# A change to a kernel

A Trainium2 kernel in Tile for eight cores. Each change is traced through the code before it is run; then its result is given, and at the end why.

## The inputs

From the reference program:

~~~python
kernel_name = 'mk_macaron_d1_jaxref_r8_7ffc76'
~~~

The reference program's inputs, by name, type and shape, before any split over the cores:

~~~text
L0_attn_up_x: bfloat16 [4, 1024, 128]
L0_attn_W_up: bfloat16 [128, 256]
L0_attn_b_up: bfloat16 [256]
L0_attn_conv_w: bfloat16 [128, 3]
L0_attn_conv_b: bfloat16 [128]
L0_attn_W_delta: bfloat16 [128, 128]
L0_attn_b_delta: bfloat16 [128]
L0_attn_W_B: bfloat16 [128, 64]
L0_attn_b_B: bfloat16 [64]
L0_attn_W_C: bfloat16 [128, 64]
L0_attn_b_C: bfloat16 [64]
L0_attn_A_log: bfloat16 [128, 64]
L0_attn_D_skip: bfloat16 [128]
L0_attn_W_down: bfloat16 [128, 128]
L0_attn_b_down: bfloat16 [128]
L0_ffn_gate_w: bfloat16 [64, 128]
L0_ffn_gate_bias: bfloat16 [64]
L0_ffn_Wg: bfloat16 [64, 88, 128]
L0_ffn_Wu: bfloat16 [64, 88, 128]
L0_ffn_Wd: bfloat16 [64, 128, 88]
L0_ffn_Sg: bfloat16 [176, 128]
L0_ffn_Su: bfloat16 [176, 128]
L0_ffn_Sd: bfloat16 [128, 176]
~~~

## The kernel

This version passes the check below.

~~~python
import heapq
import concourse.bass as bass
from concourse import mybir
from concourse.libnrt import PhysicalAddress
from concourse.masks import make_identity
from concourse.replica_groups import get_dma_mask_from_physical, logical_to_physical_core_id
F32 = mybir.dt.float32
BF = mybir.dt.bfloat16
HF = mybir.dt.float16
AF = mybir.ActivationFunctionType
OP = mybir.AluOpType
AX = mybir.AxisListType
PSUM = bass.MemoryType.PSUM
POOL = mybir.EngineType.Pool
GROUPS = [list(range(8))]
P = 128
def input_shard_spec():
    return {
        "L0_attn_up_x": (("core_a", "core_b"), None, None),
        "L0_attn_W_delta": (None, "hbm"),
        "L0_attn_b_delta": ("hbm",),
        "L0_attn_A_log": ("hbm", None),
        "L0_attn_D_skip": ("hbm",),
    }
def peer(arm, rank):
    mine = arm.pa
    pa = PhysicalAddress.from_phys(logical_to_physical_core_id(arm.logical - arm.logical % 8 + rank))
    mask = 0xFFFF if pa.phys == mine.phys else get_dma_mask_from_physical(mine.phys, pa.phys)
    return dict(pid=pa.pnc, routing_id=pa.rid, dma_engine_mask=mask)
class Op:
    __slots__ = ("eng", "cost", "fn", "deps", "after", "prio", "table", "need", "frees", "lat", "opt", "early",
                 "state", "end", "seq", "pick", "t0", "gate")
    def __init__(self, eng, cost, fn, deps, after, prio, table, need, frees, lat, opt, early, gate, seq):
        self.gate = gate
        self.eng, self.cost, self.fn = (eng, cost, fn) if isinstance(eng, tuple) else ((eng,), (cost,), fn)
        self.deps, self.after, self.prio, self.table = deps, after, prio, table
        self.need, self.frees, self.lat, self.opt, self.early = need, frees, lat, opt, early
        self.state, self.end, self.seq, self.pick = 0, None, seq, None
LENS = (256, 512, 256)
F1 = [(0, 1.0), (20, 1.0), (60, 2.0)]
F2 = [(110, 3.0), (190, 2.0), (300, 1.0)]
GP = [(50, 3.0), (80, 6.0), (180, 6.0)]
PREP = [-90, 0, 60]
LOW, HIGH, MOVE, AHEAD, RT, WT = 2, (3, 7), 6, 12, 40, 1.5
STEP = 25.0
PIECES = [(sum(LENS[:q]), L, sum(LENS[:q]) // 256) for q, L in enumerate(LENS)]
NQ = len(PIECES)
class Planner:
    HOP = 85
    def __init__(self, caps):
        self.ops, self.free = [], dict(caps)
    def add(self, eng, cost, fn, deps=(), after=(), prio=0.0, table=None, need=(), frees=(), lat=0, opt=None, early=0, gate=0):
        op = Op(eng, cost, fn, [d for d in deps if d is not None], [d for d in after if d is not None], prio, table,
                need, frees, lat, opt, early, gate, len(self.ops))
        self.ops.append(op)
        return op
    def ready(self, op, t):
        if op.gate and self.mode != "exp":
            return False
        if t < op.early:
            return False
        for d in op.deps:
            if d.state != 2 or d.end + d.lat + self.HOP > t:
                return False
        for d in op.after:
            if d.state == 0:
                return False
        if op.opt is not None and op.opt.state == 1:
            return False
        if op.opt is not None and op.opt.state == 2 and op.opt.end + self.HOP > t:
            return False
        for tag in op.need:
            if self.free[tag] < op.need.count(tag):
                return False
        return True
    def plan(self):
        engines = ("pe", "act", "dve", "pool", "sp")
        idle_at = dict.fromkeys(engines, 0.0)
        waiting = {e: [o for o in self.ops if e in o.eng] for e in engines}
        for e in engines:
            waiting[e].sort(key=lambda o: (o.prio, o.seq))
        running, order = [], []
        table = None
        self.mode = "ffn"
        gates = [o for o in self.ops if o.gate]
        cap, act_free, pend = self.free["dA"], 0.0, 0
        t, left = 0.0, len([o for o in self.ops if o.pick != "opt"])
        optional = set(id(o.opt) for o in self.ops if o.opt is not None)
        left = len(self.ops) - len(optional)
        stuck = 0
        while left:
            while running and running[0][0] <= t:
                _, _, op = heapq.heappop(running)
                op.state = 2
                for tag in op.frees:
                    self.free[tag] += 1
            while gates and gates[0].state:
                gates.pop(0)
            can = False
            if gates:
                m, self.mode = self.mode, "exp"
                can = self.ready(gates[0], t) or (self.free["dA"] > 0 and all(d.state == 2 for d in gates[0].deps))
                self.mode = m
            held = cap - self.free["dA"]
            full = gates and cap - self.free["dA"] >= HIGH[1 if gates[0].gate > 1 else 0]
            if self.mode == "exp" and (not can or full):
                self.mode = "ffn"
            elif self.mode == "ffn" and can and (held <= LOW or t - max(act_free, idle_at["act"]) > 700):
                self.mode = "exp"
            for e in engines:
                if idle_at[e] > t:
                    continue
                best, key = None, None
                looked = 0
                for op in waiting[e]:
                    if op.state:
                        continue
                    looked += 1
                    if looked > 260:
                        break
                    if not self.ready(op, t):
                        continue
                    k = op.prio
                    if e == "dve" and len(op.eng) > 1:
                        k += MOVE
                    if e == "act":
                        if id(op) in optional:
                            k += 1000
                        if op.table is not None and op.table != table:
                            k += 12
                            if self.mode == "exp" and op.table != "exp" and op.prio > -25:
                                continue
                    if best is None or k < key:
                        best, key = op, k
                    if key is not None and op.prio > key + 14:
                        break
                if best is None:
                    continue
                i = best.eng.index(e)
                cost = best.cost[i] if isinstance(best.cost, tuple) else best.cost
                if best.opt is not None:
                    if best.opt.state == 2:
                        cost -= 265
                    else:
                        best.opt.state = 3
                if e == "act" and best.table is not None and best.table != table:
                    table = best.table
                    cost += 1290
                best.state, best.pick, best.t0 = 1, e, t
                for tag in best.need:
                    self.free[tag] -= 1
                best.end = t + cost
                idle_at[e] = best.end
                if e == "act" and id(best) not in optional:
                    act_free = best.end
                heapq.heappush(running, (best.end, best.seq, best))
                order.append((t, best.seq, best))
                waiting[e] = [o for o in waiting[e] if o.state == 0]
                if id(best) not in optional:
                    left -= 1
            if not running and left:
                stuck += 1
                assert stuck < 4000, [(o.eng, o.prio, o.seq, o.need) for o in self.ops if o.state == 0][:12]
            t += STEP
        self.makespan = t
        return [o for _, _, o in order]
def kernel(tc, ins, outs):
    nc = tc.nc
    I = {k.replace("L0_", ""): v for k, v in ins.items()}
    out = outs[0]
    h_sp = nc.sync.partition_id() % 2
    h_ve = nc.vector.partition_id() % 2
    with tc.tile_pool(name="const", bufs=1) as cp, tc.tile_pool(name="work", bufs=1) as wp, \
            tc.tile_pool(name="ps", bufs=1, space=PSUM) as pp:
        xin = cp.tile([P, 8, 128], BF, name="xin")
        x = I["attn_up_x"]
        nc.sync.dma_start(xin[:], x[0, :, :].rearrange("(j p) h -> p j h", p=P))
        alog = cp.tile([64, 64], BF, name="alog")
        nc.scalar.dma_start(alog[:], I["attn_A_log"][:, :])
        gw = cp.tile([64, 128], BF, name="gw")
        nc.sync.dma_start(gw[:], I["ffn_gate_w"][:, :])
        gbias = cp.tile([P, 64], BF, name="gbias")
        nc.scalar.dma_start(gbias[:], I["ffn_gate_bias"][:].rearrange("(o e) -> o e", o=1).broadcast_to([P, 64]))
        wnat = {nm: wp.tile([P, 44, 128], BF, name="nat" + nm, tag="big", bufs=3) for nm in ("Wg", "Wu")}
        for c0, c1 in ((0, 8), (8, 24), (24, 44)):
            for nm in ("Wg", "Wu"):
                nc.sync.dma_start(
                    wnat[nm][:, c0:c1, :],
                    I["ffn_" + nm][:, :, :].flatten().rearrange("(p c h) -> p c h", p=P, h=128)[:, c0:c1, :])
        wdn = wp.tile([P, 64, 88], BF, name="natWd", tag="big", bufs=3)
        nc.sync.dma_start(wdn[:], I["ffn_Wd"][:, :, :].rearrange("e h i -> h e i"))
        snat = {}
        for nm in ("Sg", "Su"):
            t = cp.tile([88, 2, 128], BF, name="nat" + nm)
            nc.sync.dma_start(t[:], I["ffn_" + nm][:, :].rearrange("(p c) h -> p c h", c=2))
            snat[nm] = t
        sdn = cp.tile([P, 176], BF, name="natSd")
        nc.sync.dma_start(sdn[:], I["ffn_Sd"][:, :])
        wup = cp.tile([P, 192], BF, name="wup")
        wdl = cp.tile([P, 2, 64], BF, name="wdl")
        wB = cp.tile([P, 2, 64], BF, name="wB")
        wC = cp.tile([P, 2, 64], BF, name="wC")
        wdown = cp.tile([P, 128], BF, name="wdown")
        cols = cp.tile([P, 10], BF, name="cols")
        ident = cp.tile([P, P], BF, name="ident")
        make_identity(nc, ident[:])
        identf = cp.tile([P, P], F32, name="identf")
        nc.vector.tensor_copy(identf[:], ident[:])
        negh = cp.tile([P, 4], F32, name="negh")
        nc.gpsimd.memset(negh[:], -0.5)
        mone = cp.tile([P, 1], F32, name="mone")
        nc.gpsimd.memset(mone[:], -1.0)
        identh = cp.tile([P, P], HF, name="identh")
        nc.vector.tensor_copy(identh[:], ident[:])
        nc.gpsimd.memset(cols[:], 0.0)
        hst = cp.tile([P, 32], F32, name="hst")
        zbig = cp.tile([P, 126], BF, name="zbig")
        selb = cp.tile([64, 64, 64], BF, name="selb")
        colf = cp.tile([P, 10], F32, name="colf")
        cvd = cp.tile([P, 3, 128], BF, name="cvd")
        dskip = cp.tile([64, 64], BF, name="dskip")
        Am = cp.tile([P, 32], F32, name="Am")
        def col(v):
            return v.rearrange("(p o) -> p o", o=1)
        W_up, b_up = I["attn_W_up"], I["attn_b_up"]
        q = nc.sync
        for part, hh in ((0, h_sp), (64, 1 - h_sp)):
            rows = slice(part, part + 64)
            src = bass.ds(hh * 64, 64)
            q.dma_start(wup[:, rows], W_up[:, src])
            q.dma_start(wdl[rows, 0, :], I["attn_W_delta"][src, :])
            q.dma_start(wB[rows, 0, :], I["attn_W_B"][src, :])
            q.dma_start(wC[rows, 0, :], I["attn_W_C"][src, :])
            q.dma_start(wdown[rows, :], I["attn_W_down"][src, :])
            q.dma_start(cols[rows, 0:1], col(b_up[src]))
            q.dma_start(cols[rows, 1:2], col(I["attn_conv_b"][src]))
            q.dma_start(cols[rows, 2:5], I["attn_conv_w"][src, :])
            q.dma_start(cols[rows, 5:6], col(I["attn_b_delta"][:]))
            q.dma_start(cols[rows, 6:7], col(I["attn_b_B"][:]))
            q.dma_start(cols[rows, 7:8], col(I["attn_b_C"][:]))
        q.dma_start(wup[:, 128:192], W_up[:, bass.ds(128 + h_sp * 64, 64)])
        q.dma_start(cols[0:64, 8:9], col(b_up[bass.ds(128 + h_sp * 64, 64)]))
        q.dma_start(cols[0:64, 9:10], col(I["attn_D_skip"][:]))
        bdown = cp.tile([P, 128], BF, name="bdown")
        q.dma_start(bdown[:], I["attn_b_down"][:].rearrange("(o e) -> o e", o=1).broadcast_to([P, 128]))
        wgu = cp.tile([P, 44, 2, 128], BF, name="wgu")
        wdT = cp.tile([P, 44, 128], BF, name="wdT")
        sguT = cp.tile([P, 2, 2, 88], BF, name="sguT")
        sdT = cp.tile([88, 2, 128], BF, name="sdT")
        gwT = cp.tile([P, 64], F32, name="gwT")
        res = cp.tile([P, 4, 128], F32, name="res")
        dxd = [nc.dram_tensor("dxd%d" % i, [64, PIECES[i][1]], HF) for i in range(NQ)]
        NA = 16
        pl = Planner({"gu": 4, "d": 2, "o": 1, "y": 1, "sg": 4, "us": 2, "ac": NA, "a2": 6,
                      "dxb": 3, "dA": 8, "bt": 4, "ht": 3, "yt": 4})
        add = pl.add
        def ps(shape, dt, tag, bufs):
            return pp.tile(shape, dt, name="ps_" + tag, tag=tag, bufs=bufs)
        def dtile(shape, dt=F32):
            return ps(shape, dt, "d", 2)
        def mm(out, lhsT, rhs, start=True, stop=True):
            return nc.tensor.matmul(out, lhsT, rhs, start=start, stop=stop)
        def copy(e, out, in_):
            if e == "act":
                nc.scalar.activation(out, in_, AF.Copy)
            else:
                nc.vector.tensor_copy(out, in_)
        def mul(e, out, a, b):
            (nc.gpsimd if e == "pool" else nc.vector).tensor_tensor(out, a, b, OP.mult)
        T = {}
        def f_pa(e):
            T["pa"] = dtile([P, 32])
            for dd in range(2):
                mm(T["pa"][dd * 64 : dd * 64 + 64, :], alog[:],
                   ident[0:64, 0:64].rearrange("p (j t) -> p t j", t=2)[:, dd, :])
        o = add("pe", 150, f_pa, prio=-5, need=("d",), early=3500)
        o = add("act", 200, lambda e: nc.scalar.activation(Am[:], T["pa"][:], AF.Exp), [o], prio=-50, table="exp",
                frees=("d",))
        op_A = add("pool", 120, lambda e: nc.gpsimd.tensor_tensor(
            Am[:], Am[:], mone[:].broadcast_to([P, 32]), OP.mult), [o], prio=-4)
        def f_gw(e):
            T["gw"] = dtile([P, 64], BF)
            nc.tensor.transpose(T["gw"][:], gw[:], ident[0:64, 0:64])
        o = add("pe", 60, f_gw, prio=-5, need=("d",), early=3500)
        op_gw = add("dve", 131, lambda e: nc.vector.tensor_copy(gwT[:], T["gw"][:]), [o], prio=-5, frees=("d",))
        def f_late1(e):
            nc.gpsimd.memset(zbig[:], 0.0)
            nc.gpsimd.memset(zbig[0:64, 62:63], 1.0)
            nc.gpsimd.memset(zbig[64:128, 63:64], 1.0)
            nc.gpsimd.tensor_copy(selb[:], ident[0:64, 0:64].unsqueeze(2).broadcast_to([64, 64, 64]))
        op_sel = add("pool", 3750, f_late1, prio=20, early=8600)
        def f_late2(e):
            nc.gpsimd.tensor_copy(colf[:], cols[:])
            for w in (wdl, wB, wC):
                nc.gpsimd.tensor_copy(w[:, 1, :], w[:, 0, :])
            for k in range(3):
                nc.gpsimd.tensor_tensor(
                    cvd[:, k, :], ident[:], colf[:, 2 + k : 3 + k].broadcast_to([P, 128]), OP.mult)
            nc.gpsimd.tensor_tensor(
                dskip[:], ident[0:64, 0:64], colf[0:64, 9:10].broadcast_to([64, 64]), OP.mult)
        op_small = add("pool", 2000, f_late2, prio=20, early=34500)
        def norm(q, src, J, deps, prio):
            st = cp.tile([P, J, 6], F32, name="st" + q)
            mv = cp.tile([P, J, 2], F32, name="mv" + q)
            rs = cp.tile([P, J], F32, name="rs" + q)
            xn = cp.tile([P, J, 128], F32, name="xn%d" % J)
            def f1(e):
                for j in range(J):
                    nc.vector.bn_stats(st[:, j, :], src[:, j, :])
                for j in range(J):
                    nc.vector.bn_aggr(mv[:, j, :], st[:, j, :])
                nc.vector.tensor_scalar_add(rs[:], mv[:, :, 1], 1e-5)
            def f3(e):
                for j in range(J):
                    nc.vector.tensor_scalar(
                        xn[:, j, :], src[:, j, :], mv[:, j, 0:1], rs[:, j : j + 1], OP.subtract, OP.mult)
            o = add("dve", 350 + 280 * J, f1, deps, prio=prio)
            o = add("pool", 330 + 170 * J, lambda e: nc.gpsimd.tensor_tensor(rs[:], rs[:], negh[:, 0:J], OP.pow), [o],
                    prio=prio)
            o = add("dve", 60 + 256 * J, f3, [o], prio=prio)
            key = "pst" + q
            def f4(e):
                T[key] = dtile([P, J, 128])
                for j in range(J):
                    nc.tensor.transpose(T[key][:, j, :], xn[:, j, :], identf[:])
            o = add("pe", 270 * J, f4, [o], prio=prio, need=("d",))
            return o, (lambda: T[key][:].rearrange("p a b -> p (a b)"))
        def norm_T(q, src, J, deps, prio):
            o, pst = norm(q, src, J, deps, prio)
            xT = cp.tile([P, J * 128], HF, name="xT" + q)
            xTf = cp.tile([P, J * 128], F32, name="xTf%d" % J)
            o1 = add("dve", 90 + 130 * J, lambda e: nc.vector.tensor_copy(xTf[:], pst()), [o], prio=prio)
            o2 = add("act", 120 + 100 * J, lambda e: nc.scalar.activation(xT[:], pst(), AF.Copy), [o1], prio=prio,
                     frees=("d",))
            return xT, xTf, o2
        def scores(q, xTf, J, deps, prio):
            sc = cp.tile([P, J, 64], F32, name="sc" + q)
            key = "pl" + q
            def f(e):
                T[key] = dtile([P, J, 64])
                for j in range(J):
                    mm(T[key][:, j, :], xTf[:, j * 128 : (j + 1) * 128], gwT[:])
            o0 = add("pe", 220 * J, f, deps, prio=prio, need=("d",))
            o = add("act", 100 + 55 * J, lambda e: nc.scalar.activation(sc[:], T[key][:], AF.Sigmoid), [o0], prio=prio - 20,
                    table="sig", frees=("d",))
            return sc, o, o0
        def routing(q, sc, rwb, J, deps, prio):
            G = J * 8
            w64 = 70 + 66 * J
            t = {}
            def tile(nm, shape, dt=F32):
                t[nm] = cp.tile(shape, dt, name="%s_%d" % (nm, J))
                return t[nm]
            sfc = tile("sfc", [P, J, 64])
            s4 = sfc[:].rearrange("p j (g k) -> p (j g) k", k=8)
            m, n = tile("m1", [P, G, 4]), tile("n1", [P, G, 4])
            V = nc.vector
            def a0(e):
                V.tensor_add(sfc[:], sc, gbias[:].unsqueeze(1).broadcast_to([P, J, 64]))
            def a1(e, m=m, n=n):
                V.tensor_tensor(m[:], s4[:, :, 0:4], s4[:, :, 4:8], OP.max)
                V.tensor_tensor(n[:], s4[:, :, 0:4], s4[:, :, 4:8], OP.min)
            steps = [(w64, a0), (2 * w64, a1)]
            w = 2
            while w >= 1:
                m2, lo, n2 = (tile("%s%d" % (z, w), [P, G, w]) for z in ("m2", "lo", "n2"))
                def a2(e, m=m, n=n, m2=m2, lo=lo, n2=n2, w=w):
                    V.tensor_tensor(m2[:], m[:, :, 0:w], m[:, :, w : 2 * w], OP.max)
                    V.tensor_tensor(lo[:], m[:, :, 0:w], m[:, :, w : 2 * w], OP.min)
                    V.tensor_tensor(n2[:], n[:, :, 0:w], n[:, :, w : 2 * w], OP.max)
                def a3(e, lo=lo, n2=n2):
                    V.tensor_tensor(n2[:], n2[:], lo[:], OP.max)
                steps += [(240 + 20 * J * w, a2), (75 + 8 * J * w, a3)]
                m, n, w = m2, n2, w // 2
            gs, g8, grep = tile("gs", [P, J, 8]), tile("g8", [P, J, 8]), tile("grep", [P, J, 8])
            gmask, msk, t8 = tile("gmask", [P, J, 8]), tile("msk", [P, J, 64]), tile("t8", [P, J, 8])
            rep, wv, ws = tile("rep", [P, J, 64]), tile("wv", [P, J, 64]), tile("ws", [P, J])
            rwd = tile("rwd", [P, J, 64, 2], HF)
            def a4(e):
                V.tensor_add(gs[:].rearrange("p j g -> p (j g)"), m[:, :, 0], n[:, :, 0])
            def a5(e):
                for j in range(J):
                    V.max(g8[:, j, :], gs[:, j, :])
            def a6(e):
                V.memset(g8[:, :, 4:8], 3e38)
            def a7(e):
                for j in range(J):
                    V.match_replace(grep[:, j, :], g8[:, j, :], gs[:, j, :], -1e30)
            def a8(e):
                V.tensor_single_scalar(gmask[:], grep[:], -1e30, OP.is_equal)
            def a9(e):
                V.tensor_tensor(
                    msk[:].rearrange("p j (g k) -> p (j g) k", k=8), s4,
                    gmask[:].rearrange("p j g -> p (j g)").unsqueeze(2).broadcast_to([P, G, 8]), OP.mult)
            def a10(e):
                for j in range(J):
                    V.max(t8[:, j, :], msk[:, j, :])
            def a11(e):
                for j in range(J):
                    V.match_replace(rep[:, j, :], t8[:, j, :], msk[:, j, :], -1e30)
            def a12(e):
                V.scalar_tensor_tensor(wv[:], rep[:], -1e30, sc, OP.is_equal, OP.mult)
            def a13(e):
                V.tensor_reduce(ws[:], wv[:], AX.X, OP.add)
            def a14(e):
                V.tensor_scalar_add(ws[:], ws[:], 1e-20)
            def a15(e):
                V.reciprocal(ws[:], ws[:])
            def a16(e):
                for j in range(J):
                    V.tensor_scalar(
                        rwd[:, j, :, :], wv[:, j, :].unsqueeze(2).broadcast_to([P, 64, 2]),
                        ws[:, j : j + 1], 2.5, OP.mult, OP.mult)
            steps += [(80, a4), (77 * J, a5), (40, a6), (77 * J, a7), (80, a8), (w64, a9), (135 * J, a10), (135 * J, a11),
                      (w64, a12), (w64, a13), (70, a14), (70, a15), (200 * J, a16)]
            o = None
            for cost, fn in steps:
                o = add("dve", cost, fn, deps if o is None else [o], prio=prio)
            key = "prw" + q
            def f(e):
                T[key] = dtile([P, J, 128], HF)
                for j in range(J):
                    nc.tensor.transpose(T[key][:, j, :], rwd[:, j, :, :].rearrange("p a b -> p (a b)"), identh[:])
            o = add("pe", 66 * J, f, [o], prio=prio, need=("d",))
            return add(("act", "dve"), (120 + 100 * J, 70 + 140 * J),
                       lambda e: copy(e, rwb, T[key][:].rearrange("p a b -> p (a b)")), [o], prio=prio, frees=("d",))
        wd_v = wdn[:].rearrange("p e i -> p (e i)").rearrange("p (q c) -> p c q", c=44)
        def turn(key, shape, cost, f, ev, cev, prio, early):
            def g(e):
                T[key] = dtile(shape, BF)
                f(T[key])
            o = add("pe", cost, g, prio=prio, need=("d",), early=early)
            return add(("act", "dve"), cev, lambda e: ev(e, T[key]), [o], prio=prio, frees=("d",))
        op_gu, op_d = [], []
        for c0 in range(0, 44, 4):
            def f(pt, c0=c0):
                for c in range(4):
                    nc.tensor.transpose(pt[:, c, 0, :], wnat["Wg"][:, c0 + c, :], ident[:])
                    nc.tensor.transpose(pt[:, c, 1, :], wnat["Wu"][:, c0 + c, :], ident[:])
            op_gu.append(turn(
                "gu%d" % c0, [P, 4, 2, 128], 530, f, lambda e, pt, c0=c0: copy(e, wgu[:, c0 : c0 + 4, :, :], pt[:]),
                (905, 600), c0 / 4 - 0.6, 4700 if c0 < 8 else 7900 if c0 < 24 else 12000))
        for c0 in range(0, 44, 8):
            n = min(8, 44 - c0)
            def f(pt, c0=c0, n=n):
                for c in range(n):
                    nc.tensor.transpose(pt[:, c, :], wd_v[:, c0 + c, :], ident[:])
            op_d.append(turn(
                "d%d" % c0, [P, 8, 128], 66 * n, f,
                lambda e, pt, c0=c0, n=n: copy(e, wdT[:, c0 : c0 + n, :], pt[:, 0:n, :]),
                (905, 600), c0 / 4 + 1, 20500))
        def f(pt):
            for c in range(2):
                nc.tensor.transpose(pt[:, c, 0, 0:88], snat["Sg"][:, c, :], ident[0:88, 0:88])
                nc.tensor.transpose(pt[:, c, 1, 0:88], snat["Su"][:, c, :], ident[0:88, 0:88])
        op_gu.append(turn("s1", [P, 2, 2, 128], 250, f, lambda e, pt: copy(e, sguT[:], pt[:, :, :, 0:88]), (450, 320), 10.5,
                          22500))
        def f(pt):
            for c in range(2):
                nc.tensor.transpose(pt[0:88, c, :], sdn[:].rearrange("p (q c) -> p c q", c=2)[:, c, :], ident[:])
        op_d.append(turn("s2", [P, 2, 128], 140, f, lambda e, pt: copy(e, sdT[:], pt[0:88, :, :]), (330, 200), 11.5, 22500))
        chain = {"up": None, "weight": None}
        def ffn(q, xT, rwb, J, x_op, r_op, dest, src, prio, step):
            C, n = 4 // J, 128 * J
            NU = 44 // C + 1
            po = {}
            prev = None
            for u in range(NU):
                M, Cu, c, w, wd = (88, 2, 0, sguT, sdT) if u == NU - 1 else (P, C, u * C, wgu, wdT)
                pr = prio + u * step
                cols_ = Cu * n
                z = {}
                def f_up(e, z=z, M=M, Cu=Cu, c=c, w=w):
                    for k in ("g", "u"):
                        z[k] = ps([P, C, n], F32, "gu", 4)
                    for k, i0 in (("g", 0), ("u", 1)):
                        for i in range(Cu):
                            mm(z[k][0:M, i, :], w[:, c + i, i0, :], xT)
                def f_silu(e, z=z, M=M, Cu=Cu):
                    z["sg"] = wp.tile([P, C, n], HF, name="sg%d" % n, tag="sg", bufs=4)
                    nc.scalar.activation(z["sg"][0:M, 0:Cu], z["g"][0:M, 0:Cu], AF.Silu)
                def f_us(e, z=z, M=M, Cu=Cu):
                    z["us"] = wp.tile([P, C, n], HF, name="us%d" % n, tag="us", bufs=2)
                    nc.scalar.activation(z["us"][0:M, 0:Cu], z["u"][0:M, 0:Cu], AF.Copy)
                def f_mul(e, z=z, M=M, Cu=Cu):
                    z["ac"] = wp.tile([P, C, n], HF, name="ac%d" % n, tag="ac", bufs=NA)
                    nc.vector.tensor_tensor(
                        z["ac"][0:M, 0:Cu], z["sg"][0:M, 0:Cu], z.get("us", z["u"])[0:M, 0:Cu], OP.mult)
                gdep = op_gu[-1] if u == NU - 1 else op_gu[c // 4]
                o = add("pe", 1.03 * cols_, f_up, x_op + [gdep], after=[chain["up"]], prio=pr, need=("gu", "gu"))
                chain["up"] = o
                us = add("act", 490, f_us, [o], prio=pr, need=("us",))
                o = add("act", 490, f_silu, [o], prio=pr, table="silu", need=("sg",))
                o = add("dve", 605, f_mul, [o], prio=pr, need=("ac",), frees=("sg", "gu", "gu"), opt=us)
                us.frees = ()
                o.frees = o.frees
                if u < NU - 1:
                    def f_w(e, z=z):
                        z["a2"] = wp.tile([P, C, n], HF, name="a2%d" % n, tag="a2", bufs=6)
                        mul(e, z["a2"][:], z["ac"][:], rwb.unsqueeze(1).broadcast_to([P, C, n]))
                    o = add(("dve", "pool"), (345, 1110), f_w, [o, r_op], after=[chain["weight"]], prio=pr + WT,
                            need=("a2",), frees=("ac",))
                    chain["weight"] = o
                def f_down(e, z=z, u=u, M=M, Cu=Cu, c=c, wd=wd):
                    if u == 0:
                        po["t"] = ps([P, J, 128], F32, "o", 1)
                    a = z.get("a2", z["ac"])
                    for i in range(Cu):
                        for j in range(J):
                            mm(po["t"][:, j, :], a[0:M, i, j * 128 : (j + 1) * 128], wd[:, c + i, :],
                               start=(u == 0 and i == 0 and j == 0), stop=(u == NU - 1 and i == Cu - 1 and j == J - 1))
                dd = [op_d[-1]] if u == NU - 1 else [op_d[c // 8]]
                o = add("pe", 66 * Cu * J, f_down, [o] + dd, after=[prev], prio=pr - 0.5,
                        need=("o",) if u == 0 else (), frees=("a2",) if u < NU - 1 else ("ac",))
                prev = o
            return add("dve", 90 + 130 * J,
                       lambda e: nc.vector.scalar_tensor_tensor(dest, po["t"][:], 0.5, src, OP.mult, OP.add),
                       [o], prio=prio - 30, frees=("o",))
        S = [dict() for _ in range(NQ)]
        GRP = [(q, i, 1024 // L) for q, (_, L, _) in enumerate(PIECES) for i in range(L // 32)]
        NG = len(GRP)
        def prep(q, r_op, prio):
            t0, L, j0 = PIECES[q]
            J, N = L // 256, L // 2
            tiles = slice(j0, j0 + J)
            s = S[q]
            w = L / 512.0
            o, pst = norm("m%d" % q, res[:, tiles, :], J, [r_op], prio)
            nread = o
            lmine = cp.tile([P, N], HF, name="lmine%d" % q)
            lnx = cp.tile([P, 2, N], HF, name="lnx%d" % q)
            o = add("dve", 90 + 130 * J, lambda e: nc.vector.tensor_copy(lmine[:], pst()), [o], prio=prio, frees=("d",))
            def f_x(e):
                with tc.collective(replica_groups=GROUPS, stream="x%d" % q, shared_outs=[lnx[:]], sems=1) as cc:
                    (recv,) = cc.sems
                    for arm in tc.SwitchCoreId([POOL], n=128):
                        r = arm.logical % 8
                        for to in (r ^ 1, r):
                            cc.remote_dma(lnx[:, r % 2, :], lmine[:], remote_sem=recv, **peer(arm, to))
                    cc.wait_inc(recv, 32, acquire=[lnx[:]])
            x = add("pool", 700, f_x, [o], prio=prio, lat=2300)
            s["rb"] = add("pool", 150 + 235 * J, lambda e: nc.gpsimd.tensor_tensor(
                res[:, tiles, :], res[:, tiles, :], bdown[:].unsqueeze(1).broadcast_to([P, J, 128]), OP.add),
                [nread], prio=prio + 60)
            lf = cp.tile([P, L + 2], HF, name="lf%d" % q)
            s["lf"] = lf
            if q == 0:
                c = add("pool", 40, lambda e: nc.gpsimd.memset(lf[:, 0:2], 0.0), prio=prio)
            else:
                Lp = PIECES[q - 1][1]
                c = add("pool", 130, lambda e: nc.gpsimd.tensor_copy(lf[:, 0:2], S[q - 1]["lf"][:, Lp : Lp + 2]),
                        [S[q - 1]["lfop"]], prio=prio)
            lflat = lnx[:].rearrange("p a b -> p (a b)")
            z = {}
            def proj(key, lhsT, rhs, deps, M=P, cost=None, n=1):
                def f(e):
                    z[key] = dtile([P, L])
                    lhs = lhsT()
                    for k in range(n):
                        mm(z[key][0:M, :], lhs[k], rhs(k), start=(k == 0), stop=(k == n - 1))
                return add("pe", 270 * w * n, f, deps, prio=prio, need=("d",))
            def act(out, key, func, bias, deps, M=P, table=None):
                return add("act", 60 + 520 * w, lambda e: nc.scalar.activation(out, z[key][0:M, :], func, bias=bias), deps,
                           prio=prio, table=table, frees=("d",))
            o = proj("l", lambda: [wup[:, 0:128]], lambda k: lflat, [x, op_small])
            o = act(lf[:, 2 : L + 2], "l", AF.Identity, colf[:, 0:1], [o])
            s["lfop"] = o
            o = proj("c", lambda: [cvd[:, k, :] for k in range(3)], lambda k: lf[:, k : k + L], [o, c], n=3)
            xs = cp.tile([P, L], HF, name="xs%d" % q)
            o = act(xs[:], "c", AF.Silu, colf[:, 1:2], [o], table="silu")
            r = proj("r", lambda: [wup[:, 128:192]], lambda k: lflat, [x, op_small], M=64)
            rg = cp.tile([64, L], HF, name="rg%d" % q)
            r = act(rg[:], "r", AF.Silu, colf[0:64, 8:9], [r, o], M=64, table="silu")
            dlt = cp.tile([64, L], HF, name="dlt%d" % q)
            dxt = cp.tile([64, L], HF, name="dxt%d" % q)
            B2 = cp.tile([P, L], HF, name="B2%d" % q)
            C2 = cp.tile([P, L], HF, name="C2%d" % q)
            full = lambda w: (lambda: [w[:].rearrange("p a b -> p (a b)")])
            d = proj("d", full(wdl), lambda k: xs[:], [o])
            d = act(dlt[:], "d", AF.Softplus, colf[0:64, 5:6], [d, r], M=64, table="sp")
            dx = add("dve", 60 + 270 * w, lambda e: nc.vector.tensor_tensor(dxt[:], dlt[:], xs[0:64, :], OP.mult), [d],
                     prio=prio)
            s["dx"] = add("sp", 100, lambda e: nc.sync.dma_start(dxd[q][:, :], dxt[:]), [dx], prio=prio, lat=2300)
            b = proj("b", full(wB), lambda k: xs[:], [o])
            b = act(B2[:], "b", AF.Identity, colf[:, 6:7], [b])
            cc_ = proj("cc", full(wC), lambda k: xs[:], [o])
            cc_ = act(C2[:], "cc", AF.Identity, colf[:, 7:8], [cc_])
            s.update(dlt=dlt, dxt=dxt, B2=B2, C2=C2, xs=xs, rg=rg, od=d, odx=dx, ob=b, oc=cc_, org=r, ox=o)
        dxb, dA, bt, ht, yt = {}, {}, {}, {}, {}
        seen = {"e": None, "b": None, "s": None, "y": None, "r": None, "l": None}
        hcopy = {}
        def spread(key, src, q, j0, n):
            L = PIECES[q][1]
            T[key] = dtile([P, n, L])
            for b in range(n):
                j = j0 + b
                mm(T[key][:, b, :], selb[:, 2 * j : 2 * j + 2, :].rearrange("p a b -> p (a b)"), src[:])
        dx_ops = {}
        def load_dx(m, prio):
            q, i, k = GRP[2 * m]
            L = PIECES[q][1]
            def f(e):
                t = wp.tile([P, 2 * k, L], HF, name="dxb%d" % L, tag="big", bufs=3)
                v = dxd[q][2 * k * i : 2 * k * i + 4 * k, :].rearrange("(a t) b -> t a b", t=2)
                for dd in range(2):
                    nc.sync.dma_start(
                        t[dd * 64 : dd * 64 + 64, :, :], v[dd : dd + 1, :, :].broadcast_to([64, 2 * k, L]))
                dxb[m] = t
            dx_ops[m] = add("sp", 200, f, [S[q]["dx"]], after=[seen["l"]], prio=prio, need=("dxb",), lat=3600)
            seen["l"] = dx_ops[m]
        def group(g, prio):
            q, i, k = GRP[g]
            L = PIECES[q][1]
            s = S[q]
            n = 512 // L
            es = []
            for a in range(0, k, n):
                key = "e%d_%d" % (g, a)
                def f_sp(e, key=key, a=a):
                    if a == 0:
                        dA[g] = wp.tile([P, k, L], HF, name="dA%d" % L, tag="dA", bufs=8)
                    spread(key, s["dlt"], q, k * i + a, n)
                def f_ex(e, key=key, a=a):
                    for b in range(n):
                        j = k * i + a + b
                        nc.scalar.activation(dA[g][:, a + b, :], T[key][:, b, :], AF.Exp, scale=Am[:, j : j + 1])
                o = add("pe", 270, f_sp, [s["od"], op_sel, op_A], after=[seen["e"]], prio=prio - AHEAD,
                        need=("d", "dA") if a == 0 else ("d",), gate=(q + 1 if a == 0 else 0))
                seen["e"] = o
                es.append(add("act", 580 if n == 1 else 730, f_ex, [o], prio=prio - AHEAD, table="exp", frees=("d",)))
            if g < 3:
                def f_bt0(e):
                    bt[g] = wp.tile([P, k, L], HF, name="bt%d" % L, tag="bt", bufs=4)
                bs = []
                for a in range(0, k, n):
                    key = "x%d_%d" % (g, a)
                    o = add("pe", 270, lambda e, key=key, a=a: spread(key, s["dxt"], q, k * i + a, n), [s["odx"], op_sel],
                            after=[seen["e"]], prio=prio - 11, need=("d",))
                    def f_m(e, key=key, a=a):
                        if a == 0:
                            f_bt0(e)
                        nc.vector.tensor_tensor(
                            bt[g][:, a : a + n, :], s["B2"][:].unsqueeze(1).broadcast_to([P, n, L]), T[key][:], OP.mult)
                    bs.append(add("dve", 605, f_m, [o, s["ob"]], after=[seen["b"]], prio=prio - 4,
                                  need=("bt",) if a == 0 else (), frees=("d",)))
                    seen["b"] = bs[-1]
            else:
                m = g // 2
                if m not in dx_ops:
                    load_dx(m, prio - 20)
                def f_b(e):
                    bt[g] = wp.tile([P, k, L], HF, name="bt%d" % L, tag="bt", bufs=4)
                    mul(e, bt[g][:], s["B2"][:].unsqueeze(1).broadcast_to([P, k, L]),
                        dxb[m][:, k * (g % 2) : k * (g % 2) + k, :])
                last = g % 2 == 1
                bs = [add(("dve", "pool"), (605, 2080), f_b, [dx_ops[m], s["ob"]], after=[seen["b"]], prio=prio - 4,
                          need=("bt",), frees=("dxb",) if last else ())]
                seen["b"] = bs[-1]
            hd = [hcopy[j] for j in range(k * i, k * i + k) if j in hcopy] if q else []
            def f_scan(e):
                ht[g] = wp.tile([P, k, L], HF, name="ht%d" % L, tag="ht", bufs=3)
                for a in range(k):
                    j = k * i + a
                    nc.vector.tensor_tensor_scan(
                        ht[g][:, a, :], dA[g][:, a, :], bt[g][:, a, :], hst[:, j : j + 1] if q else 0.0,
                        OP.mult, OP.add)
            o = add("dve", 2100 + 60 * k, f_scan, es + bs + hd, after=[seen["s"]], prio=prio, need=("ht",),
                    frees=("dA", "bt"))
            seen["s"] = o
            if q < NQ - 1:
                h = add("act", 200, lambda e: nc.scalar.activation(hst[:, k * i : k * i + k], ht[g][:, :, L - 1], AF.Copy),
                        [o], prio=prio - 15)
                for j in range(k * i, k * i + k):
                    hcopy[j] = h
            else:
                h = None
            def f_y(e):
                yt[g] = wp.tile([P, k, L], HF, name="yt%d" % L, tag="yt", bufs=4)
                mul(e, yt[g][:], ht[g][:], s["C2"][:].unsqueeze(1).broadcast_to([P, k, L]))
            if g == NG - 1 or k * i + k == 32:
                y = add("dve", 605, f_y, [o, h, s["oc"]], after=[seen["y"]], prio=prio - 8, need=("yt",), frees=("ht",))
            else:
                y = add(("dve", "pool"), (605, 2080), f_y, [o, h, s["oc"]], after=[seen["y"]], prio=prio - 1,
                        need=("yt",), frees=("ht",))
            seen["y"] = y
            def f_r(e):
                if i == 0:
                    s["py"] = ps([64, L], F32, "y", 1)
                    mm(s["py"][:], dskip[:], s["xs"][0:64, :], start=True, stop=False)
                for a in range(k):
                    j = k * i + a
                    mm(s["py"][:], zbig[:, 62 - 2 * j : 126 - 2 * j], yt[g][:, a, :], start=False, stop=(j == 31))
            s["red"] = add("pe", 540, f_r, [y, s["ox"]], after=[seen["r"]], prio=prio - 3,
                           need=("y",) if i == 0 else (), frees=("yt",))
            seen["r"] = s["red"]
        def post(q, prio):
            t0, L, j0 = PIECES[q]
            J, N = L // 256, L // 2
            s = S[q]
            tiles = slice(j0, j0 + J)
            gat = cp.tile([64, L], HF, name="gat%d" % q)
            gown = cp.tile([P, N], HF, name="gown%d" % q)
            o = add("dve", 70 + L * 1.04, lambda e: nc.vector.tensor_tensor(gat[:], s["rg"][:], s["py"][:], OP.mult),
                    [s["red"], s["org"]], prio=prio, frees=("y",))
            def f_x(e):
                with tc.collective(replica_groups=GROUPS, stream="y%d" % q, shared_outs=[gown[:]], sems=1) as cc:
                    (recv,) = cc.sems
                    for arm in tc.SwitchCoreId([POOL], n=128):
                        r = arm.logical % 8
                        h = r % 2
                        cc.remote_dma(gown[64:128, :], gat[:, (1 - h) * N : (2 - h) * N], remote_sem=recv,
                                      **peer(arm, r ^ 1))
                        cc.remote_dma(gown[0:64, :], gat[:, h * N : (h + 1) * N], remote_sem=recv, **peer(arm, r))
                    cc.wait_inc(recv, 32, acquire=[gown[:]])
            o = add("pool", 700, f_x, [o], prio=prio, lat=2300)
            key = "pw%d" % q
            def f_w(e):
                T[key] = dtile([P, J, 128])
                for j in range(J):
                    mm(T[key][:, j, :], gown[:, j * 128 : (j + 1) * 128], wdown[:])
            o = add("pe", 70 * J, f_w, [o], prio=prio, need=("d",))
            return add("dve", 90 + 135 * J, lambda e: nc.vector.tensor_add(res[:, tiles, :], res[:, tiles, :], T[key][:]),
                       [o, s["rb"]], prio=prio, frees=("d",))
        every = [cp.tile([P, 8, L // 2], BF, name="every%d" % q) for q, (_, L, _) in enumerate(PIECES)]
        def output(q, fin, dep):
            t0, L, _ = PIECES[q]
            def f(e):
                with tc.collective(replica_groups=GROUPS, stream="z%d" % q, shared_outs=[every[q][:]], sems=1) as cc:
                    (recv,) = cc.sems
                    cc.remote_dma_broadcast_einops(
                        every[q][:], fin[:].rearrange("p a b -> p (a b)"), remote_sem=recv, repeat="R p f -> S p R f")
                    cc.wait_inc(recv, 16, acquire=[every[q][:]])
                J = L // 256
                v = every[q][:].rearrange("p (b h) (j c) -> p h j b c", h=2, j=J)
                for h in range(2):
                    for j in range(J):
                        a = t0 + h * L // 2 + j * 128
                        eng = nc.scalar if h and q == NQ - 1 else nc.sync
                        eng.dma_start(out[:, a : a + 128, :].rearrange("b p c -> p b c"), v[:, h, j, :, :])
            add("pool", 700, f, [dep], prio=-100)
        rwb1 = cp.tile([P, 512], HF, name="rwb1")
        def f_res(e):
            for t0, L, j0 in PIECES:
                J = L // 256
                nc.vector.tensor_copy(res[:, j0 : j0 + J, :], xin[:, bass.ds(h_ve * J + t0 // 128, J), :])
        o = add("dve", 450, f_res, prio=-60, early=3600)
        xT1, xTf1, o1 = norm_T("a", res[:], 4, [o], -60)
        sc1, o_s, o_p = scores("a", xTf1, 4, [o1, op_gw], -60)
        J0 = LENS[0] // 256
        o_r = [routing("a0", sc1[:, 0:J0, :], rwb1[:, 0 : 128 * J0], J0, [o_s], -40)]
        rest = routing("a1", sc1[:, J0:4, :], rwb1[:, 128 * J0 : 512], 4 - J0, [o_s, o_r[0]], 9)
        o_r += [rest] * (NQ - 1)
        for q, (t0, L, j0) in enumerate(PIECES):
            J = L // 256
            tiles = slice(j0, j0 + J)
            xr = slice(128 * j0, 128 * j0 + 128 * J)
            done = ffn("f%d" % q, xT1[:, xr], rwb1[:, xr], J, [o1, o_p], o_r[q], res[:, tiles, :], res[:, tiles, :], *F1[q])
            prep(q, done, PREP[q])
        for g in range(NG):
            q, i, k = GRP[g]
            base, step = GP[q]
            group(g, base + i * step)
            if k * i + k == 32:
                t0, L, j0 = PIECES[q]
                J = L // 256
                tiles = slice(j0, j0 + J)
                x2 = post(q, -70)
                xT, xTf, o1 = norm_T("b%d" % q, res[:, tiles, :], J, [x2], -70)
                sc, o_s, _ = scores("b%d" % q, xTf, J, [o1], 60 if q < NQ - 1 else -70)
                rwb = cp.tile([P, 128 * J], HF, name="rwbb%d" % q)
                rr = routing("b%d" % q, sc[:], rwb[:], J, [o_s], RT if q < NQ - 1 else -70)
                fin = cp.tile([P, J, 128], BF, name="fin%d" % q)
                done = ffn("h%d" % q, xT[:], rwb[:], J, [o1], rr, fin[:], res[:, tiles, :], *F2[q])
                output(q, fin, done)
        order = pl.plan()
        ET = mybir.EngineType
        with tc.manual_schedule(engines={ET.PE, ET.Activation, ET.DVE, ET.Pool}):
            for op in order:
                op.fn(op.pick)
~~~

## The check

Each version is built for the chip and then run in the instruction-level simulator with its race detector on. The run must end, and the outputs must be finite and agree with the reference within bounds. A version can fail by a data race, a semaphore race, a deadlock, NaN or inf, wrong values, a read of memory that it has not written, or a refusal by the build. The simulator fills memory that was never written with NaN and refuses most reads of bytes that still belong to an earlier tile. Tile gives a tile its slot at its first write; tiles of one tag take their slots in the order in which the code first writes them, while other ready work may be reordered; a deadlock over slots is found when the kernel is built.

## Change 1, to the kernel above

~~~diff
--- before.py
+++ after.py
@@ -36,13 +36,14 @@
         self.deps, self.after, self.prio, self.table = deps, after, prio, table
         self.need, self.frees, self.lat, self.opt, self.early = need, frees, lat, opt, early
         self.state, self.end, self.seq, self.pick = 0, None, seq, None
-LENS = (256, 512, 256)
-F1 = [(0, 1.0), (20, 1.0), (60, 2.0)]
-F2 = [(110, 3.0), (190, 2.0), (300, 1.0)]
-GP = [(50, 3.0), (80, 6.0), (180, 6.0)]
-PREP = [-90, 0, 60]
-LOW, HIGH, MOVE, AHEAD, RT, WT = 2, (3, 7), 6, 12, 40, 1.5
+LENS = (512, 512)
+F1 = [(0, 1.0), (20, 1.0)]
+F2 = [(90, 5.0), (415, 6.0)]
+GP = [(50, 5.0), (130, 0.5)]
+PREP = [-90, -90]
+LOW, HIGH, MOVE, AHEAD, RT, WT = 3, (3, 7), 12, 40, 120, 4
 STEP = 25.0
+NDA = 14
 PIECES = [(sum(LENS[:q]), L, sum(LENS[:q]) // 256) for q, L in enumerate(LENS)]
 NQ = len(PIECES)
 class Planner:
@@ -252,7 +253,7 @@
         dxd = [nc.dram_tensor("dxd%d" % i, [64, PIECES[i][1]], HF) for i in range(NQ)]
         NA = 16
         pl = Planner({"gu": 4, "d": 2, "o": 1, "y": 1, "sg": 4, "us": 2, "ac": NA, "a2": 6,
-                      "dxb": 3, "dA": 8, "bt": 4, "ht": 3, "yt": 4})
+                      "dxb": 3, "dA": NDA, "bt": 4, "ht": 3, "yt": 4})
         add = pl.add
         def ps(shape, dt, tag, bufs):
             return pp.tile(shape, dt, name="ps_" + tag, tag=tag, bufs=bufs)
@@ -341,8 +342,10 @@
                 for j in range(J):
                     mm(T[key][:, j, :], xTf[:, j * 128 : (j + 1) * 128], gwT[:])
             o0 = add("pe", 220 * J, f, deps, prio=prio, need=("d",))
-            o = add("act", 100 + 55 * J, lambda e: nc.scalar.activation(sc[:], T[key][:], AF.Sigmoid), [o0], prio=prio - 20,
-                    table="sig", frees=("d",))
+            o = add("act", 100 + 55 * J, lambda e: nc.scalar.activation(sc[:], T[key][:], AF.Exp, scale=-1.0), [o0],
+                    prio=prio - 20, table="exp", frees=("d",))
+            o = add("dve", 70 + 66 * J, lambda e: nc.vector.tensor_scalar_add(sc[:], sc[:], 1.0), [o], prio=prio)
+            o = add("dve", 70 + 66 * J, lambda e: nc.vector.reciprocal(sc[:], sc[:]), [o], prio=prio)
             return sc, o, o0
         def routing(q, sc, rwb, J, deps, prio):
             G = J * 8
@@ -618,7 +621,7 @@
                 key = "e%d_%d" % (g, a)
                 def f_sp(e, key=key, a=a):
                     if a == 0:
-                        dA[g] = wp.tile([P, k, L], HF, name="dA%d" % L, tag="dA", bufs=8)
+                        dA[g] = wp.tile([P, k, L], HF, name="dA%d" % L, tag="dA", bufs=NDA)
                     spread(key, s["dlt"], q, k * i + a, n)
                 def f_ex(e, key=key, a=a):
                     for b in range(n):
~~~

### Trace

1. The diff, hunk by hunk.
 - Constants: `LENS = (512, 512)`, so `NQ` is 2 and `PIECES` is `(0,512,0), (512,512,2)`. `F1`, `F2`, `GP` and `PREP` get two entries each; `LOW`, `MOVE`, `AHEAD`, `RT`, `WT` change; `NDA = 14` is new. This touches every tile sized by `L` or `J`.
 - Planner caps: `"dA"` goes from 8 to `NDA`.
 - `scores`: the Sigmoid becomes Exp with `scale=-1.0`, then an add of 1.0 and a reciprocal on VectorE, in place on `sc`.
 - `f_sp`: tag `"dA"` gets `bufs=NDA`.

2. Indices for two pieces. `f_res` reads `xin[:, bass.ds(h_ve * J + t0 // 128, J), :]`. With J=2, piece 0 reads blocks 0-1 or 2-3, and piece 1 reads 4-5 or 6-7; both fit in 8. `xr` is 0:256, then 256:512, within `xT1` of 512. In `output`, `a = t0 + h*256 + j*128` runs 0, 128, 256, 384 and then 512 to 896. Every row is written once.

3. Groups. `GRP` gives 16 groups per piece with k = 1024 // 512 = 2, so NG = 32. At g=3, m=1 and `GRP[2]` is (0,2,2). `load_dx` takes rows 8 to 16, which is 4 pairs, and g=3 reads `dxb[1][:, 2:4, :]`. Pairs never cross a piece because 16 is even. At g=16, m=8 reads rows 0 to 8 of `dxd[1]`. At g=31, `62 - 2*31` is 0 in `zbig`, so the slice is 0:64. `selb` goes up to 62:64. These close.

4. PSUM. `spread` has n = 512 // 512 = 1 and fills [P,1,512] fp32, 2048 bytes, one bank. `gu` is [P,2,256] fp32, 2048 bytes. `proj` is [P,512], 2048 bytes; `py` is [64,512], 2048 bytes. Tags 4 + 2 + 1 + 1 make 8 banks. In `f_down` only i=0, j=0 of u=0 has `start`. The Trainium skill's PSUM page says that one clearing matmul per bank lets later disjoint columns overwrite first, so J=2 is right.

5. `scores`. Does the new chain give the sigmoid? `activation(..., AF.Exp, scale=-1.0)` gives exp(-x), the add gives 1+exp(-x), the reciprocal 1/(1+exp(-x)). ScalarE reads PSUM, and VectorE works on fp32 SBUF; all operands are legal. The PSUM slot is freed at the Exp, its only reader. The returned `o` is the reciprocal, so `routing` follows it. Overflow would need x below about -88.

6. Shared tiles in `routing`. Names are `"%s_%d" % (nm, J)`. The old J values for a0 and a1 were 1 and 3; now both are 2, and b0 and b1 are 2 as well, with one buffer each. Could a1's first write of `sfc_2` be placed before a0's last read?
 - `rest` depends on `o_r[0]`, the final copy of a0, which follows the transpose of `rwd`. Ordered.
 - b0 after a1: a1 has priority 9 and is ready once a0 is done, while b0 needs all 16 scans of piece 0 (over 2100 each in the planner) and then `post(0)`.
 - b1 after b0: b0's routing is at 120, below piece 1's scans at 130 to 137.5. The competing spreads at 90 are gated at seven held `dA`, which leaves `d` free for b0's transpose. b1 needs all of piece 1. No cycle is found.

7. `xn2` is shared by m0, m1, b0 and b1; `xTf2` by b0 and b1. Could b0's write come between m1's write and m1's transposes? m1 runs at -90 as soon as f1 ends, and f1 (20 to 42) precedes piece 0's groups at 50 to 125. The window is narrow and not expected to be hit.

8. State across pieces. `hst` is written only in piece 0, `if q < NQ - 1`, and read by piece 1 through `hd`. `lf1` takes `lf0[:, 512:514]`, which the Identity of piece 0 wrote under `lfop`. Closed.

9. Planner. `held <= 3` and `full` at 3 alternate the mode in piece 0, yet each exp step lets a gate issue, until four are held. Scans then release them. In exp mode the prep ops at -90 are under the -25 bar, and the new score op uses table "exp". No stall appears.

10. SBUF. `dA` is [P,2,512] fp16, 2048 bytes; six more slots are 12288 bytes. What does the other side give back? Bytes per partition, rounded to 32.
 - Const tiles up to `bdown`: 16384, `selb` 8192 and `xin` 2048 included. `wgu` 22528, `wdT` 11264, `sguT` 704, `sdT` 512, `gwT` 256, `res` 2048: 53696.
 - `rwb1` 1024; norm a, `xTa`, `xTf4`, `sca` 6304; `every` 2 × 4096: 69216.
 - Prep: per piece 128 + `lmine` 512 + `lnx` 1024 + `lf` 1056 + six × 1024 = 8864; two are 17728, plus `xn2` 1024: 87968.
 - Post: per piece `gat` 1024, `gown` 512, statistics 128, `xT`, `sc`, `rwbb`, `fin` 4 × 512, which is 3712; two plus `xTf2` 1024: 96416.
 - Routing, one J=2 set: 512 + 512 + 384 + 192 + 320 + 1536 + 32 + 512 = 4000: 100416.
 - Work: big 33792, sg 4096, us 2048, ac 16384, a2 6144, dA 28672, bt 8192, ht 6144, yt 8192: 113664.
 Total 214080.

11. The Trainium skill's SBUF page gives 224 KiB less 16 KiB of descriptor scratch, about 208 KiB, or 212992 bytes. The total is 1088 over.
 Cross-check on the passing code: prep brings 69216 to 88576, post to 97600, and routing sets of 2016, 4000 and 5984 to 109600. Work with 8 `dA` slots is 101376. That sums to 210976, under the limit by 2016. The change saves 9184, mostly two routing sets, and spends 12288, so it grows by 3104. With 13 slots the total would be 212032; the fourteenth slot crosses. The page says "about" 208 KiB, so a slightly different reserve could still admit it.

12. Weighing. The dataflow, indices, banks and the sigmoid rewrite hold. The shared J=2 tiles are ordered, for a0 and a1 by the dependency on `o_r[0]`. The one fault met on every schedule is space: `bufs=NDA` with 14 slots takes SBUF 1088 bytes past the limit, which the build would meet before anything runs. The forecast is a refusal for lack of space, with real doubt because the margin is small.

Verdict before the run: the build refuses it (chance of passing: 33 in 100).

### Result

The version was refused by the build.

~~~text
ValueError: Not enough space for pool "work" with 111 kb per partition, max_allocated=0 in MemoryType.SB. There was 109.78125 kb per partition left
Pool allocated at kernel.py:198
~~~

## Trying a fix

Steps 10 and 11 found this: the 113664 bytes of `work` are the message's 111 kb; 109.78125 kb is 112416 bytes, so 1248 are missing. One `dA` slot is 2048 bytes. `NDA = 13` sets both `bufs` and the planner's cap, and still exceeds the old 8.

~~~diff
--- before.py
+++ after.py
@@ -44,5 +44,5 @@
 LOW, HIGH, MOVE, AHEAD, RT, WT = 3, (3, 7), 12, 40, 120, 4
 STEP = 25.0
-NDA = 14
+NDA = 13
 PIECES = [(sum(LENS[:q]), L, sum(LENS[:q]) // 256) for q, L in enumerate(LENS)]
 NQ = len(PIECES)
~~~

With 13 slots `work` takes 111616 bytes of the 112416 left, so 800 remain. Planner and pool keep the same count, and the seven held slots of `HIGH` stay below it. The plan may shift where a spread waits for `dA`. The refusal could have hidden an ordering fault on the shared J=2 tiles, such as `xn2`, or a deadlock; steps 6 and 7 make that unlikely, so a pass is favoured. Chance of passing: 84 in 100.

The patched version passed the check.

The pass confirms that 13 `dA` slots fit and that this plan runs clean in the check; the patched version was not run on a chip. The patch cures the fault. It gives up one of the six slots that the change added, so spreads can run one slot less far ahead of the scans. `NA = 16` is another place to save, but one 1024-byte `ac` slot is less than the missing 1248.

## Why change 1 failed

The rule that decides the case is in the message: a pool must fit what the earlier pools leave. The SBUF page of the Trainium skill puts the usable space at about 208 KiB, or 212992 bytes. The recounted `cp` tiles and the space that the build reports as left come to 212832, so 160 bytes are not explained by printed lines.

Before the change, `bufs=8` kept the work tiles at 101376 bytes beside 109600 bytes of `cp` tiles, and both fitted.

On a chip. The build refuses this version, so no program exists and nothing reaches a chip.

The trace in hindsight. The forecast was right, and for the real cause. Steps 10 and 11 decided it: the work sum is the message's figure exactly, and the pass of the patched version bears out "the fourteenth slot crosses".

False: steps 11 and 12 with "1088 over" and "1088 bytes past the limit"; the shortfall is 1248. By the same 160 bytes, step 11's "under the limit by 2016" is too wide for the first kernel.

False: step 9 with "until four are held"; `t - max(act_free, idle_at["act"]) > 700` can reopen exp mode with more held. By the same clause step 6's "gated at seven held `dA`" is not a cap either.

The result settles the doubt about the reserve: it admits no fourteenth slot. The patched version, with the same lengths and score chain, gives no sign against the dataflow and ordering of steps 2 to 8 on its schedule; the 14-slot schedule was not run.

To carry over. When a change trades tile shapes for more slots of one tag, add up both pools in bytes and compare the work pool with what the constant pool leaves, since one 2048-byte slot decided this case.
